# Selective-scan mixer, masked cross-attention and top-4 mixture-of-experts layer

A Trainium2 kernel in Tile, and a series of changes to it. Each change is traced through the code, then its result is given.

`layers` walks the sequence in chunks of `T` = 256 tokens. For each chunk it runs the input projection, a four-tap convolution, a selective scan on Vector, gating and the output projection, while the attention and routing units of the preceding batch are popped from `side` between scan steps. Most units emit their TensorE work at once and return a deferred part; `do` calls the unit, then `settle()` runs each pending part once, and `dry()` repeats that until `left` is empty. Tiles come from pools with a fixed number of slots per tag, and Tile derives every semaphore from the order in which the code emits reads and writes. `experts` then applies the 32 expert networks to rows scattered into `xbuf`, and `finish` applies the last layer normalisation.

## The inputs

The reference program's inputs, by name, type and shape:

~~~text
x: float32 [8, 512, 512]
ctx_1024: float32 [8, 512, 512]
mask_BxS2_bf1: bool [8, 512]
L0_attn_ln_w: float32 [512]
L0_attn_ln_b: float32 [512]
L0_attn_in_proj_w: float32 [512, 2048]
L0_attn_conv_w: float32 [1024, 4]
L0_attn_conv_b: float32 [1024]
L0_attn_x_proj_w: float32 [1024, 64]
L0_attn_dt_proj_w: float32 [32, 1024]
L0_attn_dt_proj_b: float32 [1024]
L0_attn_A_log: float32 [1024, 16]
L0_attn_D_param: float32 [1024]
L0_attn_out_proj_w: float32 [1024, 512]
L0_attn_res_scale: float32 [1]
L0_xattn_Wq: float32 [512, 512]
L0_xattn_bq: float32 [512]
L0_xattn_Wk: float32 [512, 512]
L0_xattn_bk: float32 [512]
L0_xattn_Wv: float32 [512, 512]
L0_xattn_bv: float32 [512]
L0_xattn_Wo: float32 [512, 512]
L0_xattn_bo: float32 [512]
L0_ffn_wg: float32 [32, 512]
L0_ffn_w1: float32 [32, 512, 512]
L0_ffn_w2: float32 [32, 512, 512]
L0_ffn_w3: float32 [32, 512, 512]
L0_ffn_sw1: float32 [512, 512]
L0_ffn_sw2: float32 [512, 512]
L0_ffn_sw3: float32 [512, 512]
~~~

## The kernel

This version passes the check below. Parts that the changes do not touch are left out, as marked.

~~~python
from contextlib import ExitStack
import concourse.bass as bass
import concourse.tile as tile
from concourse import mybir
from concourse.masks import make_identity
F32 = mybir.dt.float32
I32 = mybir.dt.int32
U8 = mybir.dt.uint8
AF = mybir.ActivationFunctionType
ALU = mybir.AluOpType
AX = mybir.AxisListType
PSUM = bass.MemoryType.PSUM
DRAM = bass.MemoryType.DRAM
P = 128
B, S, D = 8, 512, 512
DC = D // P
EPS = 1e-5
LN_EXP = "natural_log_exp_and_others"
DI = 1024
NST = 16
RANK = 32
CC = DI // P
T = 256
NT_ = T // P
NG = 4
HP = P // 2
NPB = 3
NH = 16
HD = 32
SC = S // P
E = 32
K = 4
G = 8
EG = E // G
LG = 4
N = B * S
CAP = int(1.25 * N * K / E)
SLOTS = E * CAP
CJ = CAP // P
HALF = CAP // 2
ROW = D + E + 1
def rsqrt(nc, pool, var, n, name):
    v = pool.tile([P, n], F32, tag=f"{name}v")
    nc.vector.tensor_scalar(v, var, EPS, None, ALU.add)
    r = pool.tile([P, n], F32, tag=f"{name}r")
    nc.scalar.activation(r, v, AF.Ln)
    nc.scalar.activation(r, r, AF.Exp, scale=-0.5)
    m = pool.tile([P, n], F32, tag=f"{name}m")
# ... lines 49 to 51 left out
    o = pool.tile([P, n], F32, tag=f"{name}o")
    nc.vector.tensor_tensor(o, r, m, ALU.mult)
    return o
def layernorm(nc, pool, tiles, outs, name):
    n = len(tiles)
    mv = pool.tile([P, n, 2], F32, tag=f"{name}mv")
    for j, t in enumerate(tiles):
        st = pool.tile([P, 6], F32, tag=f"{name}st")
        nc.vector.bn_stats(st, t)
        nc.vector.bn_aggr(mv[:, j, :], st)
    r = rsqrt(nc, pool, mv[:, :, 1], n, name)
    less = pool.tile([P, n], F32, tag=f"{name}less")
    nc.vector.scalar_tensor_tensor(less, mv[:, :, 0], -1.0, r, ALU.mult, ALU.mult)
    for j, (t, o) in enumerate(zip(tiles, outs)):
        nc.scalar.activation(o, t, AF.Identity, bias=less[:, j : j + 1], scale=r[:, j : j + 1])
def layers(ctx, tc, a, x1d, filld, based, xbuf):
    nc = tc.nc
    cp = ctx.enter_context(tc.tile_pool(name="l_const", bufs=1))
    sm = ctx.enter_context(tc.tile_pool(name="l_small", bufs=2))
    gm = ctx.enter_context(tc.tile_pool(name="l_gate", bufs=1))
    p1 = ctx.enter_context(tc.tile_pool(name="l_p1", bufs=1))
    p2 = ctx.enter_context(tc.tile_pool(name="l_p2", bufs=2))
    p3 = ctx.enter_context(tc.tile_pool(name="l_p3", bufs=2))
    bcp = ctx.enter_context(tc.tile_pool(name="l_bc", bufs=4))
    dp = ctx.enter_context(tc.tile_pool(name="l_dram", bufs=2, space=DRAM))
    psm = ctx.enter_context(tc.tile_pool(name="l_psm", bufs=2, space=PSUM))
    psy = ctx.enter_context(tc.tile_pool(name="l_psy", bufs=1, space=PSUM))
    pss = ctx.enter_context(tc.tile_pool(name="l_pss", bufs=2, space=PSUM))
    pso = ctx.enter_context(tc.tile_pool(name="l_pso", bufs=1, space=PSUM))
    ident = cp.tile([P, P], F32, name="l_ident")
    make_identity(nc, ident)
    twice = cp.tile([P, HP], F32, name="l_twice")
    nc.vector.tensor_tensor(twice, ident[:, 0:HP], ident[:, HP:P], ALU.add)
    def const(name, shape, src):
        t = cp.tile(shape, F32, name=f"l_{name}")
        nc.sync.dma_start(t, src)
        return t
    def rows(w):
        return w.rearrange("(c p) f -> p c f", p=P)
# ... lines 91 to 99 left out
    aneg = cp.tile([P, CC, 2, NST // NG, NG // 2], F32, name="l_aneg")
# ... lines 101 to 110 left out
    conv_tail = cp.tile([P, CC, 3], F32, name="l_conv_tail")
    state = cp.tile([P, CC, NST // NG, NG], F32, name="l_state")
    nothing = cp.tile([P, NG, 1], F32, name="l_nothing")
    nc.gpsimd.memset(nothing, 0.0)
    das = [cp.tile([P, NG, T + 1], F32, name=f"l_da{i}") for i in range(2)]
# ... lines 116 to 123 left out
    ones = cp.tile([P, P], F32, name="l_ones")
    nc.gpsimd.memset(ones, 1.0)
    before = cp.tile([P, P], F32, name="l_before")
# ... lines 127 to 129 left out
    lower = cp.tile([P, G, G], F32, name="l_lower")
# ... lines 131 to 139 left out
    early = cp.tile([P, SC, E], F32, name="l_early")
# ... lines 141 to 143 left out
    first = cp.tile([P, SC, E], F32, name="l_first")
# ... lines 145 to 147 left out
    taken = cp.tile([P, SC + 1, E], F32, name="l_taken")
    nc.gpsimd.memset(taken, 0.0)
    qas, kas = [], []
    for i in range(NPB):
        qas.append(cp.tile([P, S], F32, name=f"l_qa{i}"))
        kas.append(cp.tile([P, S], F32, name=f"l_ka{i}"))
# ... lines 154 to 156 left out
    va = cp.tile([P, SC, NH // 2, 3 * HD], F32, name="l_va")
    nc.gpsimd.memset(va[:, :, :, HD : 2 * HD], 1.0)
    mu8 = p3.tile([P, D], F32, tag="row", name="mu8").bitcast(U8)[0:B, 0:S]
    nc.sync.dma_start(mu8, a["mask"])
    fl = p3.tile([P, D], F32, tag="row", name="fl")
    nc.vector.tensor_copy(fl[0:B, :], mu8)
    nc.vector.tensor_scalar(fl[0:B, :], fl[0:B, :], -1.0, 1e8, ALU.add, ALU.mult)
    nc.sync.dma_start(filld, fl[0:B, :])
    def big(tag, name):
        return p1.tile([P, SC * (ROW if tag == "s1" else D)], F32, tag=tag, name=name)
    def quad(tag, name):
        return big(tag, name)[:, 0 : DC * S].rearrange("p (c t) -> p c t", c=DC)
    zero = big("s3", "zero")[:, 0:ROW]
    nc.gpsimd.memset(zero, 0.0)
    nc.gpsimd.iota(zero.bitcast(I32)[:, D + E :], pattern=[[0, 1]], base=N, channel_multiplier=1)
    nc.sync.dma_start(based[N : N + P, :], zero[:, 0:D])
    def clear(e):
        nc.sync.dma_start(
            xbuf[e * CAP : (e + 1) * CAP, :].rearrange("(j p) d -> p j d", p=P),
            zero.unsqueeze(1).to_broadcast([P, CJ, ROW]),
        )
    def add_to(out, in_):
        nc.gpsimd.dma_start(out=out, in_=in_, accum_op=ALU.add)
    def one_more(out, in_, then):
        add_to(out, in_)
        return then
    def pieces():
        w_in, w_out = rows(a["in_proj_w"]), rows(a["out_proj_w"])
        xs = [w_in[:, :, 2 * q * P : 2 * (q + 1) * P] for q in range(CC // 2)]
        zs = [w_in[:, :, DI + 2 * q * P : DI + 2 * (q + 1) * P] for q in range(CC // 2)]
        outs = [w_out[:, 2 * q : 2 * q + 2, :] for q in range(CC // 2)]
        n = B * (S // T)
        order = list(xs)
        for i in range(n):
            order += (outs if i else []) + zs + (xs if i + 1 < n else [])
        order += outs
        got = None
        for src in order + [None]:
            nxt = None
            if src is not None:
                nxt = p2.tile([P, 4 * 2 * P], F32, tag="wm", name="wm").rearrange(
                    "p (c f) -> p c f", c=src.shape[1]
                )
                nc.sync.dma_start(nxt, src)
            if got is not None:
                yield got
            got = nxt
    piece = pieces()
    def load_x(b, t, f):
        f["xt"] = xt = p1.tile([P, NT_, D], F32, tag="xt", name="xt")
        nc.sync.dma_start(xt, a["x"][b, t * T : (t + 1) * T, :].rearrange("(j p) d -> p j d", p=P))
    def norm_x(f):
        xt = f["xt"]
        xs = [xt[:, j, :] for j in range(NT_)]
        layernorm(nc, sm, xs, xs, "ln1")
    def flip_x(q, f):
        if q == 0:
            f["xnT"], f["xs"] = p1.tile([P, DC, T], F32, tag="xnT", name="xnT"), {}
        xn, xnT = f["xt"], f["xnT"]
        ps = psm.tile([P, 2, T], F32, tag="mm", name="ps_t")
        for i in range(2):
            dc = 2 * q + i
            for j in range(NT_):
                nc.tensor.transpose(ps[:, i, j * P : (j + 1) * P], xn[:, j, dc * P : (dc + 1) * P], ident)
        def scaled():
            for i in range(2):
                dc = 2 * q + i
                nc.scalar.activation(
                    xnT[:, dc, :], ps[:, i, :], AF.Identity, bias=lnb[:, dc : dc + 1], scale=lnw[:, dc : dc + 1]
                )
        return scaled
    def project(f, name):
        w = next(piece)
        ps = psm.tile([P, 2, T], F32, tag="mm", name=name)
        for i in range(2):
            for dc in range(DC):
                nc.tensor.matmul(
                    ps[:, i, :],
                    w[:, dc, i * P : (i + 1) * P],
                    f["xnT"][:, dc, :],
                    start=(dc == 0),
                    stop=(dc == DC - 1),
                )
        return ps
    def convolve(t, q, f):
        c0 = 2 * q
        ps = project(f, "ps_x")
        def first_tap():
            xp = p1.tile([P, 2, T + 3], F32, tag="xp", name="xp")
            nc.scalar.copy(xp[:, :, 0:3], conv_tail[:, c0 : c0 + 2, :] if t else nothing[:, 0:2, :].to_broadcast([P, 2, 3]))
            nc.scalar.copy(xp[:, :, 3:], ps)
            if t < S // T - 1:
                nc.scalar.copy(conv_tail[:, c0 : c0 + 2, :], xp[:, :, T : T + 3])
            f["xs"][q] = xs = p2.tile([P, 2, T], F32, tag="xs", name="xs", bufs=6)
            for i in range(2):
                c = c0 + i
                nc.scalar.activation(
                    xs[:, i, :], xp[:, i, 0:T], AF.Identity, bias=cb[:, c : c + 1], scale=cw[:, c, 0:1]
                )
            return lambda: tap(1, xp, xs)
        def tap(k, xp, xs):
            more = p2.tile([P, 2, T], F32, tag="tap", name="tap")
            for i in range(2):
                nc.scalar.mul(more[:, i, :], xp[:, i, k : k + T], cw[:, c0 + i, k : k + 1])
            add_to(xs, more)
            if k < 3:
                return lambda: tap(k + 1, xp, xs)
        return first_tap
    def gate_x(q, f):
        if q == 0:
            f["zs"] = p1.tile([P, CC, T], F32, tag="zs", name="zs")
        ps = project(f, "ps_z")
        return lambda: nc.scalar.copy(f["zs"][:, 2 * q : 2 * q + 2, :], ps) and None
    def silu(*tiles):
        for v in tiles:
            tc.keep_in_program_order(nc.scalar.activation(v, v, AF.Silu))
        tc.keep_in_program_order(nc.scalar.preload_act_table_set(LN_EXP))
    def x_proj(f):
        psd = psm.tile([P, 2, T], F32, tag="mm", name="ps_d")
        for c in range(CC):
            nc.tensor.matmul(
                psd[0:64, 0, :], w_x[:, c, :], f["xs"][c // 2][:, c % 2, :], start=(c == 0), stop=(c == CC - 1)
            )
        def spill():
            f["xd"] = xd = p1.tile([64, T], F32, tag="xd", name="xd")
            nc.scalar.copy(xd, psd[0:64, 0, :])
            f["scr"] = scr = dp.tile([2 * NST, T], F32, tag="scr", name="scr")
            nc.sync.dma_start(scr, xd[RANK : RANK + 2 * NST, :])
        return spill
    def bcast(f, g):
        got = []
        for r0 in (g * NG, NST + g * NG):
            t = bcp.tile([P, NG // 2, T], F32, tag="bc", name="bc")
            for r in range(2):
                n0 = r0 + r * NG // 2
                nc.sync.dma_start(
                    t[r * HP : (r + 1) * HP], f["scr"][n0 : n0 + NG // 2, :].partition_broadcast(HP)
                )
            got.append(t.unsqueeze(1).to_broadcast([P, 2, NG // 2, T]))
        return got
    def prepare(q, f):
        ps = psm.tile([P, 2, T], F32, tag="mm", name="ps_dt")
        for i in range(2):
            c = 2 * q + i
            nc.tensor.matmul(
                ps[:, i, :], w_dt[:, c * P : (c + 1) * P], f["xd"][0:RANK, :], start=True, stop=True
            )
        def exponentials():
            u = p1.tile([P, 2, T], F32, tag="u", name="u")
            dt = p1.tile([P, 2, T], F32, tag="dt", name="dt")
            for i in range(2):
                c = 2 * q + i
                nc.scalar.activation(u[:, i, :], ps[:, i, :], AF.Abs, bias=b_dt[:, c : c + 1])
                nc.scalar.activation(dt[:, i, :], ps[:, i, :], AF.Relu, bias=b_dt[:, c : c + 1])
            nc.scalar.activation(u, u, AF.Exp, scale=-1.0)
            l = p2.tile([P, 2, T], F32, tag="tap", name="l")
            nc.scalar.activation(l, u, AF.Ln, bias=1.0)
            w = p1.tile([P, 2, T], F32, tag="w", name="w")
            nc.scalar.activation(w, u, AF.Identity, bias=1.0)
            nc.scalar.activation(w, w, AF.Identity, scale=-1.0, bias=1.0)
            add_to(w, u)
            return lambda: one_more(w, l, lambda: one_more(w, dt, lambda: both(w, u)))
        def both(dt, dtx):
            nc.vector.tensor_tensor(dtx, dt, f["xs"][q], ALU.mult)
            for i in range(2):
                c = 2 * q + i
                nc.scalar.activation(
                    f["xs"][q][:, i, :], f["xs"][q][:, i, :], AF.Identity, scale=dpar[:, c : c + 1]
                )
            f["ready", q] = []
            for src in (dt, dtx):
                to = p2.tile([P, 2, 2, T], F32, tag=f"both{len(f['ready', q])}", name="both")
                for r in range(2):
                    for j in range(2):
                        nc.sync.dma_start(to[r * HP : (r + 1) * HP, :, j, :], src[j * HP : (j + 1) * HP])
                f["ready", q].append(to)
        return exponentials
    def decays(c, g, dt, da):
        for n in range(NG):
            j, m = n // 2, n % 2
            nc.scalar.activation(da[:, n, 1:], dt[:, c % 2, j, :], AF.Exp, scale=aneg[:, c, j, g, m : m + 1])
    def carry(t, c, g):
        last = state[:, c, g].unsqueeze(2)
        h = p3.tile([P, NG, T + 1], F32, tag="h", name="h", bufs=4)
        nc.scalar.copy(h[:, :, 0:1], last if t else nothing)
        return h
    def scan(t, c, g, dtx, bc, da, h):
        steps = h.rearrange("p (j m) t -> p j m t", j=2)[:, :, :, 1:]
        nc.vector.tensor_tensor(
            steps, dtx[:, c % 2].unsqueeze(2).to_broadcast([P, 2, NG // 2, T]), bc[0], ALU.mult
        )
        flat = h.rearrange("p n t -> p (n t)")
        nc.vector.tensor_tensor_scan(flat, da.rearrange("p n t -> p (n t)"), flat, 0.0, ALU.mult, ALU.add)
        if t < S // T - 1:
            nc.vector.tensor_copy(state[:, c, g].unsqueeze(2), h[:, :, T : T + 1])
    def collect(c, g, h, bc, py, f):
# ... lines 353 to 363 left out
        for m in range(NG // 2):
            for j in range(2):
                s = (g, m, c % 2)
                nc.tensor.matmul(
                    py[j * HP : (j + 1) * HP, c % 2, :],
                    twice,
                    h[:, j * 2 + m, 1:],
# ... lines 371 to 373 left out
    def gated(q, f, py):
        f["xs"].pop(q)
        pair = f["zs"][:, 2 * q : 2 * q + 2, :]
        nc.vector.tensor_tensor(pair, pair, py, ALU.mult)
    def back(half, b, t, f):
        if half == 0:
            f["o"] = p1.tile([P, NT_, D], F32, tag="xt", name="o")
            f["po"] = [psm.tile([P, D], F32, tag="mm", name="po") for j in range(NT_)]
        yg, o, pos = f["zs"], f["o"], f["po"]
        for q in range(half * CC // 4, (half + 1) * CC // 4):
            w = next(piece)
            for j in range(NT_):
                for i in range(2):
                    c = 2 * q + i
                    nc.tensor.matmul(
                        pos[j], yg[:, c, j * P : (j + 1) * P], w[:, i, :], start=(c == 0), stop=(c == CC - 1)
                    )
        if half == 0:
            return
        x = a["x"][b, t * T : (t + 1) * T, :].rearrange("(j p) d -> p j d", p=P)
        def scaled():
            for j in range(NT_):
                nc.scalar.mul(o[:, j, :], pos[j], rs)
            add_to(o, x)
            return lambda: one_more(o, x, norm)
        def norm():
            outs = [o[:, j, :] for j in range(NT_)]
            layernorm(nc, sm, outs, outs, "ln2")
            r0 = b * S + t * T
            nc.sync.dma_start(x1d[r0 : r0 + T, :].rearrange("(j p) d -> p j d", p=P), o)
        return scaled
    loaded = {}
    def load(name):
        loaded[name] = w = p2.tile([P, DC, D], F32, tag="wa", name="wa")
        nc.sync.dma_start(w, rows(a[name]))
    def new(shape, name):
        return gm.tile([P, SC, *shape], F32, tag=name, name=name)
    def wide(t, shape):
        return t.to_broadcast([P, SC, *shape])
    def pick(b, x2t, x2T, st):
        pl = psm.tile([P, SC, E], F32, tag="mm", name="ps_l")
        for j in range(SC):
            for dc in range(DC):
                nc.tensor.matmul(
                    pl[:, j, :], x2T[:, dc, j * P : (j + 1) * P], wg[:, dc, :], start=(dc == 0), stop=(dc == DC - 1)
                )
        return lambda: choose(b, x2t, pl, st)
    def choose(b, x2t, pl, st):
# ... lines 422 to 427 left out
        nc.vector.reciprocal(m1, m1)
        nc.vector.tensor_tensor(sc, sc, wide(m1, [E]), ALU.mult)
        gs = new([G], "g_gs")
        nc.vector.tensor_reduce(gs.unsqueeze(3), sc.rearrange("p j (g e) -> p j g e", g=G), AX.X, ALU.max)
        rank = new([G], "g_rank")
        square = [P, SC, G, G]
        other = gs.unsqueeze(2).to_broadcast(square)
        own = gs.unsqueeze(3).to_broadcast(square)
        both = p3.tile([P, D], F32, tag="row", name="g_eq").rearrange("p (n j g h) -> p n j g h", n=2, j=SC, g=G)
        eq, gt = both[:, 0], both[:, 1]
        nc.vector.tensor_tensor(eq, other, own, ALU.is_equal)
        nc.vector.tensor_tensor(eq, eq, lower.unsqueeze(1).to_broadcast(square), ALU.mult)
        nc.vector.tensor_tensor(gt, other, own, ALU.is_gt)
        nc.vector.tensor_tensor(gt, gt, eq, ALU.add)
        nc.vector.tensor_reduce(rank.unsqueeze(3), gt, AX.X, ALU.add)
        nc.vector.tensor_scalar(rank, rank, float(LG), None, ALU.is_lt)
        kept = rank.unsqueeze(3).to_broadcast([P, SC, G, EG])
        work = new([E], "g_work")
        w4 = work.rearrange("p j (g e) -> p j g e", g=G)
        nc.vector.tensor_tensor(w4, sc.rearrange("p j (g e) -> p j g e", g=G), kept, ALU.mult)
        nc.vector.tensor_scalar(rank, rank, -1.0, None, ALU.add)
        nc.vector.tensor_tensor(w4, w4, kept, ALU.add)
        picked = []
        w = new([K], "g_w")
        for k in range(K):
            nc.vector.tensor_reduce(w[:, :, k : k + 1], work, AX.X, ALU.max)
            oh = gm.tile([P, SC, E], F32, tag=f"g_oh{k}", name="g_oh")
# ... lines 455 to 478 left out
    def place(picked, any_, st):
        flat = any_.rearrange("p j e -> p (j e)")
        pbn = psm.tile([P, 2, SC * E], F32, tag="mm", name="ps_b")
        pb, pn = pbn[:, 0, :], pbn[:, 1, :]
        nc.tensor.matmul(pb, before, flat, start=True, stop=True)
        nc.tensor.matmul(pn, ones, flat, start=True, stop=True)
        return lambda: locate(picked, pb, pn, st)
    def locate(picked, pb, pn, st):
# ... lines 487 to 501 left out
        st["dest"] = dest = gm.tile([P, SC, K], I32, tag="g_dest", name="dest")
        nc.vector.tensor_scalar(dest, ds_, float(SLOTS), None, ALU.add)
    def send(j, st):
        for k in range(K):
            put = nc.gpsimd.indirect_dma_start(
                out=xbuf,
                out_offset=bass.IndirectOffsetOnAxis(ap=st["dest"][:, j, k : k + 1], axis=0),
                in_=st["x2t"][:, j, :],
                in_offset=None,
                bounds_check=SLOTS - 1,
                oob_is_err=False,
            )
            tc.declare_no_dep(put.ins, group="slots", reason="other slots")
            tc.add_to_no_dep_group("slots", put.ins)
    def units(b):
        st = {}
        todo = []
        def unit(weight):
            return lambda fn: todo.append((weight, fn, False))
        @unit(0)
        def _():
            load("Wv")
            st["cT"] = cT = quad("s2", "cT")
            nc.sync.dma_start(cT, rows(a["ctx"][b]))
            st["mk"] = mk = p1.tile([P, S], U8, tag="mk", name="mk")
            nc.sync.dma_start(mk, a["mask"][b : b + 1, :].to_broadcast([P, S]))
            st["x1T"] = quad("s1", "x1T")
        def fetch(j, more=None):
            st["xr", j] = xr = p2.tile([P, D], F32, tag="xr", name="xr")
            nc.sync.dma_start(xr, x1d[b * S + j * P : b * S + (j + 1) * P, :])
            if more is not None:
                add_to(xr, more)
        def flip(j):
            xr = st.pop(("xr", j))
            if j + 1 < SC:
                fetch(j + 1)
            ps = psm.tile([P, DC, P], F32, tag="mm", name="ps_tr")
            for dc in range(DC):
                nc.tensor.transpose(ps[:, dc, :], xr[:, dc * P : (dc + 1) * P], ident)
            return lambda: nc.scalar.copy(st["x1T"][:, :, j * P : (j + 1) * P], ps) and None
        def dense(lhs, rhs):
            ps = psm.tile([P, S], F32, tag="mm", name="ps_p")
            for dc in range(DC):
                nc.tensor.matmul(ps, lhs(dc), rhs(dc), start=(dc == 0), stop=(dc == DC - 1))
            return ps
        def values(pc):
            if pc == 0:
                load("Wk")
            w, cT = loaded["Wv"], st["cT"]
            ps = dense(lambda dc: cT[:, dc, pc * P : (pc + 1) * P], lambda dc: w[:, dc, :])
            return lambda: nc.scalar.copy(
                va[:, pc].rearrange("p i (j d) -> p i j d", d=HD)[:, :, 0:3:2, :],
                ps.rearrange("p (i j d) -> p i j d", j=2, d=HD),
            ) and None
        def keys(oc):
            if oc == 0:
                load("Wq")
                st["kT"] = quad("s4", "kT")
            w, cT = loaded["Wk"], st["cT"]
            ps = dense(lambda dc: w[:, dc, oc * P : (oc + 1) * P], lambda dc: cT[:, dc, :])
            return lambda: nc.vector.scalar_tensor_tensor(
                st["kT"][:, oc, :], ps, bk[:, oc : oc + 1], st["mk"], ALU.add, ALU.mult
            ) and None
        def queries(oc):
            if oc == 0:
                load("Wo")
                st["qT"] = quad("s3", "qT")
            w, x1T = loaded["Wq"], st["x1T"]
            ps = dense(lambda dc: w[:, dc, oc * P : (oc + 1) * P], lambda dc: x1T[:, dc, :])
            return lambda: nc.scalar.activation(
                st["qT"][:, oc, :], ps, AF.Identity, bias=bq[:, oc : oc + 1], scale=HD**-0.5
            ) and None
        def spread(i):
            n = (b * NH // 2 + i) % NPB
            st[i] = qa, ka = qas[n], kas[n]
            for j in range(2):
                r0, r1 = (i % 2) * 2 * HD + j * HD, j * 2 * HD
                nc.sync.dma_start(qa[r1 : r1 + HD, :], st["qT"][r0 : r0 + HD, i // 2, :])
                nc.sync.dma_start(ka[r1 : r1 + HD, :], st["kT"][r0 : r0 + HD, i // 2, :])
                nc.sync.dma_start(ka[r1 + HD : r1 + HD + 1, :], filld[b : b + 1, :])
        def maximum(i, lt):
            qa, ka = st[i]
            if lt == 0:
                st["mx", i] = p2.tile([P, SC, 2], F32, tag="mx", name="mx")
            ps = pss.tile([P, 2, S], F32, tag="sc", name="ps_s")
            for j in range(2):
                r = slice(j * 2 * HD, j * 2 * HD + HD + 1)
                nc.tensor.matmul(ps[:, j, :], qa[r, lt * P : (lt + 1) * P], ka[r, :], start=True, stop=True)
            mx = st["mx", i]
            return lambda: nc.vector.tensor_reduce(mx[:, lt, :].unsqueeze(2), ps, AX.X, ALU.max) and None
        def negate(i):
            mx = st.pop(("mx", i))
            pm = psm.tile([P, S], F32, tag="mm", name="ps_m")
            for lt in range(SC):
                nc.tensor.transpose(pm[0:2, lt * P : (lt + 1) * P], mx[:, lt, :], ident)
            def put():
                nm = p3.tile([P, D], F32, tag="row", name="nm")
                nc.scalar.mul(nm[0:2, :], pm[0:2, :], -1.0)
                for j in range(2):
                    r0 = j * 2 * HD + HD + 1
                    nc.sync.dma_start(st[i][0][r0 : r0 + 1, :], nm[j : j + 1, :])
            return put
        def weigh(i, kc):
            qa, ka = st[i]
            ps = pss.tile([P, 2, S], F32, tag="sc", name="ps_t")
            for j in range(2):
                r = slice(j * 2 * HD, j * 2 * HD + HD + 2)
                nc.tensor.matmul(ps[:, j, :], ka[r, kc * P : (kc + 1) * P], qa[r, :], start=True, stop=True)
            def exponentials():
                st["eT", i, kc] = eT = p2.tile([P, 2, S], F32, tag="eT", name="eT")
                nc.scalar.activation(eT, ps, AF.Exp)
            return exponentials
        def gather(i, kc):
            if kc == 0:
                st["po"] = pso.tile([P, S], F32, tag="po", name="po")
                if i == 0:
                    st["attT"] = quad("s2", "attT")
            po, eT = st["po"], st.pop(("eT", i, kc))
            for j in range(2):
                nc.tensor.matmul(
# ... lines 622 to 629 left out
            def split():
                raw = p3.tile([P, D], F32, tag="row", name="raw")
                nc.scalar.copy(raw, po)
                if i % 2 == 0:
                    st["total"] = p1.tile([P, S], F32, tag="total", name="total")
                attT, total, oc = st["attT"], st["total"], i // 2
                for j in range(2):
                    r0, r1 = (0, HD) if j == 0 else (3 * HD, 2 * HD)
                    to = slice((i % 2) * 2 * HD + j * HD, (i % 2) * 2 * HD + (j + 1) * HD)
                    nc.sync.dma_start(attT[to, oc, :], raw[r0 : r0 + HD, :])
                    nc.sync.dma_start(total[to, :], raw[r1 : r1 + HD, :])
            return split
        def divide(oc):
            attT, total = st["attT"], st["total"]
            r = p3.tile([P, D], F32, tag="row", name="r")
            nc.scalar.activation(r, total, AF.Ln)
            nc.scalar.activation(r, r, AF.Exp, scale=-1.0)
            nc.vector.tensor_tensor(total, total, r, ALU.mult)
            nc.vector.scalar_tensor_tensor(total, total, -2.0, r, ALU.add, ALU.mult)
            nc.vector.scalar_tensor_tensor(
                attT[:, oc, :], attT[:, oc, :], -1.0, total, ALU.mult, ALU.mult
            )
        def output(lt):
            if lt == 0:
                st["x2t"] = big("s1", "x2t").rearrange("p (j r) -> p j r", j=SC)
                st["x2"] = [st["x2t"][:, j, 0:D] for j in range(SC)]
            xr = st.pop(("xr", lt))
            if lt + 1 < SC:
                fetch(lt + 1, bo)
            w, attT = loaded["Wo"], st["attT"]
            pp = dense(lambda dc: attT[:, dc, lt * P : (lt + 1) * P], lambda dc: w[:, dc, :])
            def add_up():
                nc.vector.tensor_tensor(st["x2"][lt], pp, xr, ALU.add)
                if lt == SC - 1:
                    layernorm(nc, sm, st["x2"], st["x2"], "ln3")
            return add_up
        def flip2(j):
            if j == 0:
                load("sw3")
                st["x2T"] = quad("s4", "x2T")
            ps = psm.tile([P, DC, P], F32, tag="mm", name="ps_tr")
            for dc in range(DC):
                nc.tensor.transpose(ps[:, dc, :], st["x2"][j][:, dc * P : (dc + 1) * P], ident)
            return lambda: nc.scalar.copy(st["x2T"][:, :, j * P : (j + 1) * P], ps) and None
        def hidden(name, ic):
            x2T = st["x2T"]
# ... lines 676 to 681 left out
            def use():
                if name == "sw3":
                    nc.vector.tensor_tensor(hT[:, ic, :], hT[:, ic, :], ps, ALU.mult)
                    return
                nc.scalar.copy(hT[:, ic, :], ps)
                if ic == DC - 1:
                    silu(hT)
            return use
        def shared(j):
            w, hT = loaded["sw2"], st["hT"]
            pz = dense(lambda dc: hT[:, dc, j * P : (j + 1) * P], lambda dc: w[:, dc, :])
            def out():
                z = p3.tile([P, D], F32, tag="row", name="z")
                nc.vector.tensor_tensor(z, pz, st["x2"][j], ALU.add)
                r0 = b * S + j * P
                nc.sync.dma_start(based[r0 : r0 + P, :], z)
            return out
        def add(weight, fn, *args, dry=False):
            todo.append((weight, lambda: fn(*args), dry))
        for j in range(SC):
            add(3.4, values, j)
        for j in range(DC):
            add(3.4, keys, j)
            if j == 2:
                add(0, fetch, 0)
        for j in range(SC):
            add(0.5, flip, j)
        for j in range(DC):
            add(3.4, queries, j, dry=(j == 0))
        add(0, spread, 0)
        add(0, spread, 1)
        pairs, ahead = NH // 2, SC + 2
        late = []
        def max_at(m):
            if late:
                add(0.4, negate, late.pop(), dry=True)
            if m < pairs * SC:
                add(0.9, maximum, m // SC, m % SC)
                if m % SC == SC - 1:
                    late.append(m // SC)
        for m in range(ahead):
            max_at(m)
        add(0, load, "sw1")
        for n in range(pairs * SC + 4):
            i, k = n // SC, n % SC
            if k == 0 and i + 2 < pairs:
                add(0, spread, i + 2)
            max_at(n + ahead)
            if i < pairs:
                add(0.9, weigh, i, k)
            if 0 < n <= pairs * SC:
                add(0.9, gather, (n - 1) // SC, (n - 1) % SC)
            if n > 3 and (n - 3) % (2 * SC) == 0:
                add(0, divide, (n - 3) // (2 * SC) - 1, dry=(n > pairs * SC))
        add(0, fetch, 0, bo)
        for lt in range(SC):
            add(3.4, output, lt)
        for j in range(SC):
            add(0.5, flip2, j, dry=(j == 0))
        for ic in range(DC):
            add(3.4, hidden, "sw1", ic, dry=(ic == 0))
            if ic == 0:
                add(1.5, lambda: pick(b, st["x2t"], st["x2T"], st))
        for ic in range(DC):
            add(3.4, hidden, "sw3", ic)
            if ic == (2 if b == B - 1 else 3):
                add(0.5, lambda: place(*st["picked"], st))
        sends = [(0, send, j, st) for j in range(SC)]
        if b == B - 1:
# ... lines 751 to 758 left out
    rep = p3.tile([P, D], F32, tag="row", name="rep")
    psb = psm.tile([P, D], F32, tag="mm", name="ps_bo")
# ... lines 761 to 769 left out
    def settle():
        got = [part() for part in left]
        left[:] = [x for x in got if x]
    def dry():
        while left:
            settle()
    def do(fn, *args, first=False):
        if first:
            dry()
        rest = fn(*args)
        settle()
        if rest:
            left.append(rest)
    def work(k):
        front = 6.9 if k in (1, 2) else 3.4 if 3 <= k < 7 or k in (10, 13, 16, 19, 24) else 1.0 if k % 8 in (1, 3) else 0.0
        return 1.2 + front
    f = {}
    load_x(0, 0, f)
    norm_x(f)
    for q in range(DC // 2):
        do(flip_x, q, f)
    for q in range(CC // 2):
        do(convolve, 0, q, f, first=True)
    dry()
    silu(*f["xs"].values())
    do(x_proj, f)
    dry()
    do(prepare, 0, f)
    dry()
    bc, n = bcast(f, 0), 0
    decays(0, 0, f["ready", 0][0], das[0])
    old, side = None, []
    for i, (b, t) in enumerate(chunks):
        nf = {}
        after = chunks[i + 1] if i + 1 < len(chunks) else None
        if t == 0 and b:
            side, spent = units(b - 1), 0.0
            own = [work(k) for k in range(len(steps))] * 2
            whole = sum(own) + sum(x[0] for x in side)
        py = None
        for k, (q, g, ci) in enumerate(steps):
            if ci == 0:
                if (q, g) != (CC // 2 - 1, NST // NG - 1):
                    bcn = bcast(f, (g + 1) % (NST // NG))
                else:
                    bcn = bcast(nf, 0) if after else None
            h = carry(t, 2 * q + ci, g)
            if k + 1 < len(steps) or after:
                nq, ng, ni = steps[(k + 1) % len(steps)]
                decays(2 * nq + ni, ng, (f if k + 1 < len(steps) else nf)["ready", nq][0], das[(n + 1) % 2])
            scan(t, 2 * q + ci, g, f["ready", q][1], bc, das[n % 2], h)
            n += 1
            if k % 8 == 0:
                if k:
                    gated(q - 1, f, py)
                elif old:
                    gated(CC // 2 - 1, old[2], old[3])
                py = psy.tile([P, 2, T], F32, tag="py", name="py")
            if k in (1, 2) and old:
                do(back, k - 1, *old[:3], first=True)
            if 3 <= k < 7:
                do(gate_x, k - 3, f, first=(k == 3))
            if k == 7:
                dry()
                silu(f["zs"])
            if k % 8 == 3:
                if q + 1 < CC // 2:
                    do(prepare, q + 1, f)
                elif after:
                    do(prepare, 0, nf)
            if after:
                if k == 5:
                    load_x(*after, nf)
                if k == 7:
                    norm_x(nf)
                if k == 9:
                    for j in range(DC // 2):
                        do(flip_x, j, nf)
                if k in (10, 13, 16, 19):
                    do(convolve, after[1], (k - 10) // 3, nf, first=(k == 10))
                if k == 23:
                    dry()
                    silu(*nf["xs"].values())
                if k == 24:
                    do(x_proj, nf)
            if side and (k >= 3 or t and k == 0):
                at = t * len(steps) + k + 1
                while side and spent + sum(own[:at]) <= whole * at / len(own):
                    w, fn, alone = side.pop(0)
                    spent += w
                    do(fn, first=alone)
            settle()
            collect(2 * q + ci, g, h, bc, py, f)
            if ci == 1:
                bc = bcn
            if i < 2 and k % 2:
                clear(i * E // 2 + k // 2)
        while t and side:
            _, fn, alone = side.pop(0)
            do(fn, first=alone)
        old = (b, t, f, py)
        f = nf
    gated(CC // 2 - 1, old[2], old[3])
    for j in range(2):
        do(back, j, *old[:3], first=True)
    dry()
    for _, fn, alone in units(B - 1):
        do(fn, first=alone)
    dry()
def experts(ctx, tc, a, xbuf, based):
    nc = tc.nc
    cp = ctx.enter_context(tc.tile_pool(name="e_const", bufs=1))
    wp = ctx.enter_context(tc.tile_pool(name="e_w", bufs=2))
    p2 = ctx.enter_context(tc.tile_pool(name="e_p2", bufs=2))
    psh = ctx.enter_context(tc.tile_pool(name="e_psh", bufs=4, space=PSUM))
    pst = ctx.enter_context(tc.tile_pool(name="e_pst", bufs=2, space=PSUM))
    pso = ctx.enter_context(tc.tile_pool(name="e_pso", bufs=2, space=PSUM))
    ident = cp.tile([P, P], F32, name="e_ident")
    make_identity(nc, ident)
    def load(e):
        got = []
        xe = p2.tile([P, CJ, ROW], F32, tag="xe", name="xe")
        nc.sync.dma_start(xe, xbuf[e * CAP : (e + 1) * CAP, :].rearrange("(j p) d -> p j d", p=P))
        got.append(xe)
        for n in ("w1", "w3", "w2"):
            w = wp.tile([P, DC, D], F32, tag=n, name=n)
            nc.sync.dma_start(w, a[n][e].rearrange("(c p) f -> p c f", p=P))
            got.append(w)
        return got
    nxt = load(0)
    for e in range(E):
        xe, w1, w3, w2 = nxt
        nxt = load(e + 1) if e + 1 < E else None
        xT = p2.tile([P, DC, CAP], F32, tag="xT", name="xT")
        for j in range(CJ):
            ps = pst.tile([P, D], F32, tag="tr", name="ps_t")
# ... lines 906 to 908 left out
        hT = p2.tile([P, DC, CAP], F32, tag="hT", name="hT")
        for ic in range(DC):
            for hf in range(2):
                cols = slice(hf * HALF, (hf + 1) * HALF)
                p_1 = psh.tile([P, HALF], F32, tag="h", name="ps_h1")
# ... lines 914 to 917 left out
                p_3 = psh.tile([P, HALF], F32, tag="h", name="ps_h3")
# ... lines 919 to 924 left out
        for j in range(CJ):
            po = pso.tile([P, D], F32, tag="po", name="po")
# ... lines 927 to 930 left out
            y = p2.tile([P, D], F32, tag="y", name="y", bufs=2 * CJ)
# ... lines 932 to 940 left out
def finish(ctx, tc, based, out):
    nc = tc.nc
    sm = ctx.enter_context(tc.tile_pool(name="c_small", bufs=4))
    pp = ctx.enter_context(tc.tile_pool(name="c_p", bufs=4))
    tc.keep_in_program_order(nc.scalar.preload_act_table_set(LN_EXP))
    for i in range(B):
        rows = slice(i * S, (i + 1) * S)
        acc = pp.tile([P, SC, D], F32, tag="acc", name="acc")
        nc.sync.dma_start(acc, based[rows, :].rearrange("(j p) d -> p j d", p=P))
        o = pp.tile([P, SC, D], F32, tag="o", name="o")
        layernorm(nc, sm, [acc[:, j, :] for j in range(SC)], [o[:, j, :] for j in range(SC)], "ln4")
        nc.scalar.dma_start(out[rows, :].rearrange("(j p) d -> p j d", p=P), o)
def program(tc, a, out):
    nc = tc.nc
    with tc.tile_pool(name="dram", bufs=1, space=DRAM) as dram:
        x1d = dram.tile([N, D], F32, name="x1d")
        filld = dram.tile([B, S], F32, name="filld")
        based = dram.tile([N + P, D], F32, name="based")
        xbuf = dram.tile([SLOTS, ROW], F32, name="xbuf")
# ... lines 960 to 966 left out
def kernel(**inputs):
# ... lines 968 to 971 left out
    def cols(v):
        return v.reshape(-1, P).T
# ... lines 974 to 981 left out
    for name, v in inputs.items():
# ... lines 983 to 985 left out
        args[short] = nc.dram_tensor(f"in_{short}", v.shape, mybir.dt.from_np(v.dtype), kind="ExternalInput").ap()
    out = nc.dram_tensor("out", (N, D), F32, kind="ExternalOutput").ap()
# ... lines 988 to 992 left out
~~~

## The check

Each version is built for the chip and then run in the instruction-level simulator with its race detector on. The run must end, and the outputs must be finite and agree with the reference within bounds. A version can fail by a data race (a PSUM bank conflict among them), a semaphore race, a deadlock, NaN or inf, wrong values, a read of memory that it has not written, or a refusal by the build. The simulator fills memory that was never written with NaN and refuses most reads of bytes that still belong to an earlier tile. Tile gives a tile its slot at its first write; tiles of one tag take their slots in the order in which the code first writes them, while other ready work may be reordered; a deadlock over slots is found when the kernel is built.

## Change 1, to the kernel above

~~~diff
--- before.py
+++ after.py
@@ -253,14 +253,14 @@
                 nc.scalar.activation(
                     xs[:, i, :], xp[:, i, 0:T], AF.Identity, bias=cb[:, c : c + 1], scale=cw[:, c, 0:1]
                 )
-            return lambda: tap(1, xp, xs)
-        def tap(k, xp, xs):
-            more = p2.tile([P, 2, T], F32, tag="tap", name="tap")
-            for i in range(2):
-                nc.scalar.mul(more[:, i, :], xp[:, i, k : k + T], cw[:, c0 + i, k : k + 1])
-            add_to(xs, more)
-            if k < 3:
-                return lambda: tap(k + 1, xp, xs)
+            def other_taps():
+                for i in range(2):
+                    acc = xs[:, i, :]
+                    for k in range(1, 4):
+                        nc.vector.scalar_tensor_tensor(
+                            acc, xp[:, i, k : k + T], cw[:, c0 + i, k : k + 1], acc, ALU.mult, ALU.add
+                        )
+            return other_taps
         return first_tap
     def gate_x(q, f):
         if q == 0:
@@ -309,27 +309,28 @@
                 nc.scalar.activation(u[:, i, :], ps[:, i, :], AF.Abs, bias=b_dt[:, c : c + 1])
                 nc.scalar.activation(dt[:, i, :], ps[:, i, :], AF.Relu, bias=b_dt[:, c : c + 1])
             nc.scalar.activation(u, u, AF.Exp, scale=-1.0)
-            l = p2.tile([P, 2, T], F32, tag="tap", name="l")
+            l = p1.tile([P, 2, T], F32, tag="l", name="l")
             nc.scalar.activation(l, u, AF.Ln, bias=1.0)
-            w = p1.tile([P, 2, T], F32, tag="w", name="w")
+            w = dtx = p1.tile([P, 2, T], F32, tag="dtx", name="dtx")
             nc.scalar.activation(w, u, AF.Identity, bias=1.0)
-            nc.scalar.activation(w, w, AF.Identity, scale=-1.0, bias=1.0)
-            add_to(w, u)
-            return lambda: one_more(w, l, lambda: one_more(w, dt, lambda: both(w, u)))
-        def both(dt, dtx):
-            nc.vector.tensor_tensor(dtx, dt, f["xs"][q], ALU.mult)
-            for i in range(2):
-                c = 2 * q + i
-                nc.scalar.activation(
-                    f["xs"][q][:, i, :], f["xs"][q][:, i, :], AF.Identity, scale=dpar[:, c : c + 1]
-                )
-            f["ready", q] = []
-            for src in (dt, dtx):
-                to = p2.tile([P, 2, 2, T], F32, tag=f"both{len(f['ready', q])}", name="both")
-                for r in range(2):
-                    for j in range(2):
-                        nc.sync.dma_start(to[r * HP : (r + 1) * HP, :, j, :], src[j * HP : (j + 1) * HP])
-                f["ready", q].append(to)
+            def both():
+                nc.vector.scalar_tensor_tensor(w, w, -1.0, u, ALU.add, ALU.subtract)
+                nc.vector.tensor_tensor(l, l, w, ALU.subtract)
+                nc.vector.tensor_tensor(dt, dt, l, ALU.add)
+                nc.vector.tensor_tensor(dtx, dt, f["xs"][q], ALU.mult)
+                for i in range(2):
+                    c = 2 * q + i
+                    nc.scalar.activation(
+                        f["xs"][q][:, i, :], f["xs"][q][:, i, :], AF.Identity, scale=dpar[:, c : c + 1]
+                    )
+                f["ready", q] = []
+                for src in (dt, dtx):
+                    to = p2.tile([P, 2, 2, T], F32, tag=f"both{len(f['ready', q])}", name="both")
+                    for r in range(2):
+                        for j in range(2):
+                            nc.sync.dma_start(to[r * HP : (r + 1) * HP, :, j, :], src[j * HP : (j + 1) * HP])
+                    f["ready", q].append(to)
+            return both
         return exponentials
     def decays(c, g, dt, da):
         for n in range(NG):
~~~

The change replaces the accumulating DMAs of the convolution taps and of the softplus in `prepare` with `scalar_tensor_tensor` and `tensor_tensor` instructions, and moves the scratch tiles to tags `l` and `dtx`. Two things are to be checked: whether every read of `xp` in `other_taps` precedes the next write into its single slot, and whether `w` is fully consumed in `both` before `dtx`, the same tile, is overwritten.

In the prologue, `do(convolve, 0, q, f, first=True)` starts with `dry()`, which runs `first_tap` and `other_taps` of the preceding `q`. In the chunk loop the calls come at `k` = 10, 13, 16 and 19, and every step calls `settle()` after them. The settles of two steps emit `first_tap` and then the six `scalar_tensor_tensor` instructions, so every read of one `xp` is in the program before the next `xp` is first written. `acc` is read and rewritten by each tap. The Trainium skill's page "VectorE: DVE Perf Modes" says the drain alone does not make that safe; Tile's semaphores do.

`both` forms (`w` - 1) - `u` in `w`, and the next instruction, `l` - `w`, is its last reader. `dt` + `l` follows, and only then does the product with `f["xs"][q]` overwrite the tile as `dtx`. All four run on Vector's FIFO queue with the overwrite tracked behind the subtract. `prepare` is called at `k % 8 == 3`, and two settles emit `both` before the `decays` call of step 7 looks up `f["ready", nq]`.

Verdict: it passes the check.

Result: the version passed the check.

## Change 2, to the kernel above

~~~diff
--- before.py
+++ after.py
@@ -714,7 +714,7 @@
         late = []
         def max_at(m):
             if late:
-                add(0.4, negate, late.pop(), dry=True)
+                add(0.4, negate, late.pop())
             if m < pairs * SC:
                 add(0.9, maximum, m // SC, m % SC)
                 if m % SC == SC - 1:
~~~

The change queues `negate` without `dry=True`, so pending deferred parts are no longer all run before it. Two things are to be checked: whether the `tensor_reduce` that `maximum` defers has written every column of `mx` before `negate` transposes it, and whether the `nm` rows that `put` sends into `qas` are issued before `weigh` reads them.

`do` evaluates `rest = fn(*args)` before it calls `settle()`, so a part deferred earlier is emitted behind the new unit's own instructions. `maximum` emits two matmuls and defers the `tensor_reduce` into `mx[:, lt, :]`. `max_at(3)` queues `maximum` for pair 0 with `lt` = 3, and `max_at(4)` queues `negate` for pair 0 as the very next unit. For later pairs `weigh` and `gather` stand between, and their `do` calls emit the last reduce.

For pair 0, no settle separates the two when one pass of `while side` pops both, and by the printed weights the pass at `k` = 19 of the chunk with `t` = 0 does. `negate` then emits its four transposes while `left` still holds the fourth reduce. The reduces for `lt` = 0, 1 and 2 are out; the transpose for `lt` = 3 reads two columns that nothing has written, and the reduce follows it as a later write. The first `mx` tile sits in memory never written, so NaN reaches the last `P` columns of `pm[0:2, :]`.

`put` itself is settled ahead of `weigh`, so it only carries the NaN on towards `qas`.

Verdict: it produces NaN or inf.

Result: the version produced NaN or inf.

~~~text
NonfiniteError: ps_m_3151 has 256 nan elements, 25%
~~~

## Change 3, on top of change 1

This one passes the check and is taken as given; later changes start from it.

~~~diff
--- before.py
+++ after.py
@@ -376,9 +376,12 @@
         f["xs"].pop(q)
         pair = f["zs"][:, 2 * q : 2 * q + 2, :]
         nc.vector.tensor_tensor(pair, pair, py, ALU.mult)
+    def twice_x(b, t, f):
+        f["o"] = o = p1.tile([P, NT_, D], F32, tag="xt", name="o")
+        nc.sync.dma_start(o, a["x"][b, t * T : (t + 1) * T, :].rearrange("(j p) d -> p j d", p=P))
+        nc.scalar.mul(o, o, 2.0)
     def back(half, b, t, f):
         if half == 0:
-            f["o"] = p1.tile([P, NT_, D], F32, tag="xt", name="o")
             f["po"] = [psm.tile([P, D], F32, tag="mm", name="po") for j in range(NT_)]
         yg, o, pos = f["zs"], f["o"], f["po"]
         for q in range(half * CC // 4, (half + 1) * CC // 4):
@@ -391,18 +394,14 @@
                     )
         if half == 0:
             return
-        x = a["x"][b, t * T : (t + 1) * T, :].rearrange("(j p) d -> p j d", p=P)
-        def scaled():
-            for j in range(NT_):
-                nc.scalar.mul(o[:, j, :], pos[j], rs)
-            add_to(o, x)
-            return lambda: one_more(o, x, norm)
         def norm():
             outs = [o[:, j, :] for j in range(NT_)]
+            for j in range(NT_):
+                nc.vector.scalar_tensor_tensor(outs[j], pos[j], rs, outs[j], ALU.mult, ALU.add)
             layernorm(nc, sm, outs, outs, "ln2")
             r0 = b * S + t * T
             nc.sync.dma_start(x1d[r0 : r0 + T, :].rearrange("(j p) d -> p j d", p=P), o)
-        return scaled
+        return norm
     loaded = {}
     def load(name):
         loaded[name] = w = p2.tile([P, DC, D], F32, tag="wa", name="wa")
@@ -434,10 +433,10 @@
         square = [P, SC, G, G]
         other = gs.unsqueeze(2).to_broadcast(square)
         own = gs.unsqueeze(3).to_broadcast(square)
-        both = p3.tile([P, D], F32, tag="row", name="g_eq").rearrange("p (n j g h) -> p n j g h", n=2, j=SC, g=G)
-        eq, gt = both[:, 0], both[:, 1]
+        eq = gm.tile(square, F32, tag="g_eq", name="g_eq")
         nc.vector.tensor_tensor(eq, other, own, ALU.is_equal)
         nc.vector.tensor_tensor(eq, eq, lower.unsqueeze(1).to_broadcast(square), ALU.mult)
+        gt = gm.tile(square, F32, tag="g_gt", name="g_gt")
         nc.vector.tensor_tensor(gt, other, own, ALU.is_gt)
         nc.vector.tensor_tensor(gt, gt, eq, ALU.add)
         nc.vector.tensor_reduce(rank.unsqueeze(3), gt, AX.X, ALU.add)
@@ -527,11 +526,9 @@
             st["mk"] = mk = p1.tile([P, S], U8, tag="mk", name="mk")
             nc.sync.dma_start(mk, a["mask"][b : b + 1, :].to_broadcast([P, S]))
             st["x1T"] = quad("s1", "x1T")
-        def fetch(j, more=None):
+        def fetch(j):
             st["xr", j] = xr = p2.tile([P, D], F32, tag="xr", name="xr")
             nc.sync.dma_start(xr, x1d[b * S + j * P : b * S + (j + 1) * P, :])
-            if more is not None:
-                add_to(xr, more)
         def flip(j):
             xr = st.pop(("xr", j))
             if j + 1 < SC:
@@ -656,11 +653,12 @@
                 st["x2"] = [st["x2t"][:, j, 0:D] for j in range(SC)]
             xr = st.pop(("xr", lt))
             if lt + 1 < SC:
-                fetch(lt + 1, bo)
+                fetch(lt + 1)
             w, attT = loaded["Wo"], st["attT"]
             pp = dense(lambda dc: attT[:, dc, lt * P : (lt + 1) * P], lambda dc: w[:, dc, :])
             def add_up():
-                nc.vector.tensor_tensor(st["x2"][lt], pp, xr, ALU.add)
+                nc.vector.tensor_tensor(xr, pp, xr, ALU.add)
+                nc.vector.tensor_tensor(st["x2"][lt], xr, bo, ALU.add)
                 if lt == SC - 1:
                     layernorm(nc, sm, st["x2"], st["x2"], "ln3")
             return add_up
@@ -715,7 +713,7 @@
         late = []
         def max_at(m):
             if late:
-                add(0.4, negate, late.pop(), dry=True)
+                add(0.4, negate, late.pop())
             if m < pairs * SC:
                 add(0.9, maximum, m // SC, m % SC)
                 if m % SC == SC - 1:
@@ -734,7 +732,7 @@
                 add(0.9, gather, (n - 1) // SC, (n - 1) % SC)
             if n > 3 and (n - 3) % (2 * SC) == 0:
                 add(0, divide, (n - 3) // (2 * SC) - 1, dry=(n > pairs * SC))
-        add(0, fetch, 0, bo)
+        add(0, fetch, 0)
         for lt in range(SC):
             add(3.4, output, lt)
         for j in range(SC):
@@ -782,7 +780,7 @@
         if rest:
             left.append(rest)
     def work(k):
-        front = 6.9 if k in (1, 2) else 3.4 if 3 <= k < 7 or k in (10, 13, 16, 19, 24) else 1.0 if k % 8 in (1, 3) else 0.0
+        front = 6.9 if k in (1, 2) else 3.4 if 3 <= k < 7 or k in (12, 15, 18, 21, 24) else 1.0 if k in (11, 26) else 0.0
         return 1.2 + front
     f = {}
     load_x(0, 0, f)
@@ -790,7 +788,7 @@
     for q in range(DC // 2):
         do(flip_x, q, f)
     for q in range(CC // 2):
-        do(convolve, 0, q, f, first=True)
+        do(convolve, 0, q, f, first=(q == 0))
     dry()
     silu(*f["xs"].values())
     do(x_proj, f)
@@ -826,6 +824,8 @@
                 elif old:
                     gated(CC // 2 - 1, old[2], old[3])
                 py = psy.tile([P, 2, T], F32, tag="py", name="py")
+            if k == 0 and old:
+                twice_x(*old[:3])
             if k in (1, 2) and old:
                 do(back, k - 1, *old[:3], first=True)
             if 3 <= k < 7:
@@ -841,13 +841,13 @@
             if after:
                 if k == 5:
                     load_x(*after, nf)
-                if k == 7:
+                if k == 9:
                     norm_x(nf)
-                if k == 9:
+                if k == 11:
                     for j in range(DC // 2):
                         do(flip_x, j, nf)
-                if k in (10, 13, 16, 19):
-                    do(convolve, after[1], (k - 10) // 3, nf, first=(k == 10))
+                if k in (12, 15, 18, 21):
+                    do(convolve, after[1], (k - 12) // 3, nf, first=(k == 12))
                 if k == 23:
                     dry()
                     silu(*nf["xs"].values())
@@ -871,6 +871,7 @@
         old = (b, t, f, py)
         f = nf
     gated(CC // 2 - 1, old[2], old[3])
+    twice_x(*old[:3])
     for j in range(2):
         do(back, j, *old[:3], first=True)
     dry()
~~~

## Change 4, on top of change 3

~~~diff
--- before.py
+++ after.py
@@ -175,11 +175,6 @@
             xbuf[e * CAP : (e + 1) * CAP, :].rearrange("(j p) d -> p j d", p=P),
             zero.unsqueeze(1).to_broadcast([P, CJ, ROW]),
         )
-    def add_to(out, in_):
-        nc.gpsimd.dma_start(out=out, in_=in_, accum_op=ALU.add)
-    def one_more(out, in_, then):
-        add_to(out, in_)
-        return then
     def pieces():
         w_in, w_out = rows(a["in_proj_w"]), rows(a["out_proj_w"])
         xs = [w_in[:, :, 2 * q * P : 2 * (q + 1) * P] for q in range(CC // 2)]
@@ -243,10 +238,13 @@
         ps = project(f, "ps_x")
         def first_tap():
             xp = p1.tile([P, 2, T + 3], F32, tag="xp", name="xp")
-            nc.scalar.copy(xp[:, :, 0:3], conv_tail[:, c0 : c0 + 2, :] if t else nothing[:, 0:2, :].to_broadcast([P, 2, 3]))
+            if t == 0:
+                nc.gpsimd.memset(xp[:, :, 0:3], 0.0)
+            else:
+                nc.gpsimd.tensor_copy(xp[:, :, 0:3], conv_tail[:, c0 : c0 + 2, :])
             nc.scalar.copy(xp[:, :, 3:], ps)
             if t < S // T - 1:
-                nc.scalar.copy(conv_tail[:, c0 : c0 + 2, :], xp[:, :, T : T + 3])
+                nc.gpsimd.tensor_copy(conv_tail[:, c0 : c0 + 2, :], xp[:, :, T : T + 3])
             f["xs"][q] = xs = p2.tile([P, 2, T], F32, tag="xs", name="xs", bufs=6)
             for i in range(2):
                 c = c0 + i
@@ -713,7 +711,7 @@
         late = []
         def max_at(m):
             if late:
-                add(0.4, negate, late.pop())
+                add(0.4, negate, late.pop(), dry=True)
             if m < pairs * SC:
                 add(0.9, maximum, m // SC, m % SC)
                 if m % SC == SC - 1:
~~~

The change deletes `add_to` and `one_more`, moves the writes of `xp[:, :, 0:3]` and `conv_tail` to GpSimd, and restores the drain before `negate`. Two things are to be checked: whether `xp[:, :, 0:3]` holds zeros or the preceding chunk's `conv_tail` before any tap reads it, and whether every column of `mx` is written before `negate` transposes it.

`S // T` is 2, so `t` is 0 or 1. At `t` = 0 `first_tap` clears `xp[:, :, 0:3]` by `memset` and later copies `xp[:, :, T : T + 3]` into `conv_tail`; at `t` = 1 it reads those columns back and does not write them. Both copies keep every value in its partition. The Trainium skill's "GPSIMD Engine Reference" gives each Q7 core its own 16 partitions, so the core that stored a tail also loads it. The head is written before the `AF.Identity` activations and `other_taps` are emitted, and Tile makes Scalar and Vector wait for GpSimd. In the prologue `left` holds `other_taps` of one `q` ahead of `first_tap` of the next, so the single `xp` slot is read out before it is reused. No printed line still calls `add_to` or `one_more`.

`maximum` for pair 0 with `lt` = 3 is queued directly before `negate`. `dry=True` makes `do` empty `left` first, which emits the fourth `tensor_reduce`. All 4 × 2 columns of `mx` are then written in program order ahead of the four transposes.

Verdict: it passes the check.

Result: the version passed the check.
